# A change to a kernel

A Trainium2 kernel in raw Bass. Each change is traced through the code before it is run; then its result is given, and at the end why.

## The inputs

From the reference program:

~~~python
kernel_name = 'mk_seq_postln_d1_jaxref_r4_970e31'
~~~

The reference program's inputs, by name, type and shape:

~~~text
L0_attn_x: float32 [4, 1024, 256]
L0_attn_Wq: float32 [256, 16, 64]
L0_attn_bq: float32 [16, 64]
L0_attn_Wk: float32 [256, 16, 64]
L0_attn_bk: float32 [16, 64]
L0_attn_Wv: float32 [256, 16, 64]
L0_attn_bv: float32 [16, 64]
L0_attn_Wo: float32 [16, 64, 256]
L0_attn_bo: float32 [256]
L0_ffn_w_ln1: float32 [256]
L0_ffn_w_ln2: float32 [256]
L0_ffn_W_kvd: float32 [256, 64]
L0_ffn_W_qd: float32 [256, 64]
L0_ffn_W_ku: float32 [64, 128]
L0_ffn_W_qu: float32 [64, 128]
L0_ffn_W_vu: float32 [64, 256]
L0_ffn_W_ropeq: float32 [64, 128]
L0_ffn_W_ropek: float32 [256, 128]
L0_ffn_W_o: float32 [256, 256]
L0_ffn_Wg_s: float32 [256, 256]
L0_ffn_Wu_s: float32 [256, 256]
L0_ffn_Wd_s: float32 [256, 256]
L0_ffn_Wg_r: float32 [7, 256, 256]
L0_ffn_Wu_r: float32 [7, 256, 256]
L0_ffn_Wd_r: float32 [7, 256, 256]
L0_ffn_W_router: float32 [256, 7]
L0_ffn_routing_bias: float32 [7]
~~~

## The kernel

This version passes the check below. Parts that the changes do not touch are left out, as marked.

~~~python
from contextlib import ExitStack
import concourse.bass as bass
import concourse.mybir as mybir
import numpy as np
ALU = mybir.AluOpType
ACT = mybir.ActivationFunctionType
AX = mybir.AxisListType
F32 = mybir.dt.float32
# ... lines 9 to 14 stand in the diff
HALF = 512
NH = S // HALF
HEADS, HD = 16, 64
PAIRS = HEADS * HD // P
LN_EPS = 1e-5
Z_EPS = 1e-6
DMA = 16
def linear_attention(nc, x, Wq, bq, Wk, bk, Wv, bv, Wo, bo, x1):
    XW = D + 1
    STEPS = PAIRS + 3
    ring_x = []
    for s in range(STEPS):
        if s < PAIRS:
            ring_x.append(("kx", s))
        if s >= 3:
            ring_x.append(("m", s - 3))
    ring_x += [("out", t) for t in range(ST)]
    X_OF = {use: i for i, use in enumerate(ring_x)}
    XN = len(ring_x)
    XP = PAIRS
    TK = ST // 2
    KN = ST * NH
    AN = TK + KN
    assert XN % 2 == 0 and AN % 2 == 0 and XP % 2 == 0
    with ExitStack() as ctx:
        def sb(name, shape, dt=F32):
            return ctx.enter_context(nc.sbuf_tensor(name, shape, dt))
        def ps(name):
            return ctx.enter_context(nc.psum_tensor(name, [P, HALF], F32))
        def sem(name):
            return ctx.enter_context(nc.semaphore(name))
        wq_hi, wq_lo, wk_hi, wk_lo = (sb(n, [P, DC, HEADS * HD], F32R) for n in ("wq_hi", "wq_lo", "wk_hi", "wk_lo"))
        wv = sb("wv", [P, DC, HEADS * HD])
        wo = sb("wo", [P, PAIRS, D])
        ident = sb("ident1", [P, P])
        bq_c = sb("bq_c", [P, PAIRS])
        bq1_c = sb("bq1_c", [P, PAIRS])
        bv_c = sb("bv_c", [P, PAIRS])
        bk1 = sb("bk1", [P, HEADS * HD])
        bo_b = sb("bo_b", [P, D])
        neg1 = sb("neg1", [P, 1])
        bvwo = sb("bvwo", [P, PAIRS, D])
        xs = sb("xs", [P, ST, XW])
        xT_hi, xT_lo = sb("xT_hi", [P, DC, S], F32R), sb("xT_lo", [P, DC, S], F32R)
        qf = sb("qf", [P, PAIRS, S])
        kf = sb("kf", [P, ST, HEADS * HD])
        wq, wk = qf[:, 0:DC, :], kf[:, 0:DC, :]
        ke, ku = sb("ke", [P, 4, HALF]), sb("ku", [P, 4, HALF])
        qe, qu = ke, ku
        kx = sb("kx", [P, PAIRS, XW])
        kxT = sb("kxT", [P, 2, DC, P])
        kvT = sb("kvT", [P, 2, P])
        mm = kx[:, :, 0:D]
        ksb = sb("ksb", [P, PAIRS, 32])
        den = sb("den", [P, HALF // 2])
        z = sb("z", [P, HALF // 2])
        z_hi = sb("z_hi", [P, HALF // 2], F32R)
        zc = sb("zc", [P, HALF // 2], F32R)
        lo_rows = sb("lo_rows", [P, 1])
        pick = sb("pick", [P, PAIRS, 4, P], F32R)
        res = sb("res", [P, ST, D])
        h = res
        bvr = res[:, 0:4, :].rearrange("p s (a d) -> p (s a) d", d=P)
        bst = sb("bst", [P, ST, 6])
        mv = sb("mv", [P, ST, 2])
        ve, rstd, mhalf = sb("ve", [P, ST]), sb("rstd", [P, ST]), sb("mhalf", [P, ST])
        eps = sb("eps", [P, ST])
        psA = [ps(f"psA{i}") for i in range(2)]
        psQ = [ps(f"psQ{i}") for i in range(2)]
        psX = [ps(f"psX{i}") for i in range(2)]
        psT, psV = ps("psT"), ps("psV")
        k_in, q_in, o_in = sem("k_in"), sem("q_in"), sem("o_in")
        x_in = sem("x_in")
        r_in = sem("r_in")
        st_done = sem("st_done")
        const_ready, pick_step = sem("const_ready"), sem("pick_step")
# ... lines 91 to 134 left out
        def _(pool):
            pool.memset(ident[:], 0.0).then_inc(const_ready, 1)
# ... lines 137 to 144 left out
            pool.affine_select(out=ident[:], in_=ident[:], compare_op=ALU.not_equal, fill=1.0, base=0,
# ... lines 146 to 151 left out
            for part in range(2):
                for i in range(2):
                    cols = pick[:, :, :, HD * i:HD * i + HD]
                    pool.wait_ge(pick_step, 6 + 2 * part + i)
                    pool.affine_select(out=cols, in_=cols, compare_op=ALU.not_equal, fill=1.0, base=-(HEADS * part + i),
                                       pattern=[[-2, PAIRS], [-32, 4], [0, HD]], channel_multiplier=1).then_inc(pick_step, 1)
            pool.wait_ge(o_in, 4 * DMA)
            def batch(b, last):
                pool.wait_ge(r_in, b * DMA + DMA)
                pool.tensor_tensor(res[:], res[:], bo_b[:].unsqueeze(1).broadcast_to([P, ST, D]),
                                   ALU.add).then_inc(r_ready, 1)
                pool.wait_ge(mv_ready, b * ST + ST)
                pool.tensor_tensor(ve[:], mv[:, :, 1], eps[:], ALU.add).then_inc(rs_step, 1)
# ... lines 165 to 170 left out
        def _(act):
            act.sem_inc(q_free, 2)
            def k_exp(b):
                for n in range(KN):
                    act.wait_ge(a_used, b * AN + (TK + n + 1))
                    nc.scalar.activation(ke[:, n % 4, :], ku[:, n % 4, :], ACT.Exp, bias=neg1[:]).then_inc(e_ready, 1)
                    if isinstance(b, int) and b == 0 and n == KN // 2:
# ... lines 178 to 216 left out
        def _(dve):
            dve.sem_inc(qe_free, 4)
            def turned_x(b):
                for n in range(TK):
                    dve.wait_ge(a_ready, b * AN + (n + 1))
                    cols, src = slice(n * 256, (n + 1) * 256), psA[n % 2][:].rearrange("p (c t) -> p c t", c=DC)
# ... lines 223 to 227 left out
            dve.tensor_scalar(bk1[:], bk1[:], 1.0, None, ALU.add).then_inc(bias_ready, 1)
# ... lines 229 to 231 left out
            def other_weights():
                dve.wait_ge(w_hi_ready, 2)
                dve.tensor_tensor(wq_lo[:], wq, wq_hi[:], ALU.subtract).then_inc(w_lo_ready, 1)
                dve.tensor_scalar(bq1_c[:], bq_c[:], 1.0, None, ALU.add).then_inc(bias_ready, 1)
# ... lines 236 to 246 left out
            def k_features(b, z_of=None):
# ... lines 248 to 254 left out
                for n in range(KN):
# ... lines 256 to 259 left out
                    dve.tensor_tensor(ku[:, n % 4, :], psA[(TK + n) % 2][:], bk1[:, cols], ALU.add).then_inc(a_used, 1)
# ... lines 261 to 271 left out
            def batch(b, last):
# ... lines 273 to 277 left out
                for i, (what, p) in enumerate(ring_x[:2 * PAIRS]):
# ... lines 279 to 281 left out
                    else:
                        dve.scalar_tensor_tensor(mm[:, p, :], bvwo[:, p, :], kx[:, p, D:XW], psX[i % 2][:, 0:D],
                                                 ALU.mult, ALU.add).then_inc(x_used, 1)
# ... lines 285 to 288 left out
                dve.tensor_scalar(den[:], psV[:, 0:HALF // 2], Z_EPS, None, ALU.add).then_inc(z_step, 1)
# ... lines 290 to 294 left out
                dve.scalar_tensor_tensor(zc[:], z_hi[:].bitcast(F32), lo_rows[:], z[:], ALU.mult, ALU.add).then_inc(zc_ready, 1)
# ... lines 296 to 304 left out
                for t in range(ST + 2):
                    if t < ST:
                        i = X_OF[("out", t)]
                        dve.wait_ge(x_ready, b * XN + (XP + i + 1))
                        dve.tensor_tensor(h[:, t, :], psX[i % 2][:, 0:D], res[:, t, :], ALU.add).then_inc(x_used, 1)
# ... lines 310 to 328 left out
        def _(pe):
# ... lines 330 to 336 left out
            def turn_x(b, first, pairs=range(TK)):
                pe.wait_ge(x_in, b * DMA + DMA)
                for n in pairs:
                    if not (first and n < 2):
                        pe.wait_ge(a_used, b * AN + (n - 1))
                    for c in range(DC):
                        for j in range(2):
                            at = (c * 2 + j) * P
                            last = pe.transpose(psA[n % 2][:, at:at + P], xs[:, 2 * n + j, c * P:(c + 1) * P], ident[:])
# ... lines 346 to 356 left out
            def k_product(b, z_of=None):
                for n in range(KN):
# ... lines 359 to 361 left out
                    product(psA[(TK + n) % 2][:], lambda c: xT_hi[:, c, tok], lambda c: xT_lo[:, c, tok],
# ... lines 363 to 374 left out
            def batch(b, last_batch):
# ... lines 376 to 382 left out
                for s in range(STEPS):
# ... lines 384 to 390 left out
                    if 0 <= s - 1 < PAIRS:
# ... lines 392 to 395 left out
                        for c in range(DC):
                            last = pe.transpose(psT[:, c * P:(c + 1) * P], kx[:, p, c * P:(c + 1) * P], ident[:])
# ... lines 398 to 446 left out
QK_ROWS = 96
RMS_EPS = 1e-5
VW = 32
def latent_projections(nc, x1, w_ln1, W_kvd, W_qd, W_ku, W_qu, W_vu, W_ropeq, W_ropek, rope, qp, kp, v_dram):
# ... lines 451 to 454 left out
    with ExitStack() as ctx:
        def sb(name, shape, dt=F32):
            return ctx.enter_context(nc.sbuf_tensor("lp_" + name, shape, dt))
        def sem(name):
            return ctx.enter_context(nc.semaphore("lp_" + name))
        ident = sb("ident2", [P, P])
# ... lines 461 to 475 left out
        part = sb("part", [P, 4, 3, S], BF16)
# ... lines 477 to 481 left out
        const_ready, w_ready = sem("const2_ready"), sem("w2_ready")
# ... lines 483 to 488 left out
        def _(sp):
# ... lines 490 to 507 left out
            def batch(b, last):
                def store(j):
# ... lines 510 to 512 left out
                    for i in range(3):
                        sp.dma_start(dst[b, i, rows, :], part[:, j, i, :]).then_inc(part_out[j], DMA)
# ... lines 515 to 531 left out
        def _(pool):
            pool.memset(w_v[:], 0.0).then_inc(const_ready, 1)
            pool.memset(w_up[:], 0.0).then_inc(const_ready, 1)
            pool.memset(ident[:], 0.0).then_inc(const_ready, 1)
# ... lines 536 to 541 left out
            pool.affine_select(out=ident[:], in_=ident[:], compare_op=ALU.not_equal, fill=1.0, base=0,
                               pattern=[[-1, P]], channel_multiplier=1).then_inc(const_ready, 1)
            def norm(b):
# ... lines 545 to 549 left out
                pool.tensor_tensor(rms[:], rms[:], eps[:], ALU.add).then_inc(rms_step, 1)
            def batch(b, last):
                for j in range(4):
# ... lines 553 to 555 left out
                    pool.tensor_tensor(part[:, j, 2, :], r1[:, j, :], part[:, j, 1, :], ALU.subtract).then_inc(l_ready, 1)
# ... lines 557 to 561 left out
        def _(act):
# ... lines 563 to 574 left out
            def high(b, j, src):
                act.wait_ge(part_out[j], b * PARTS + 1)
                nc.scalar.copy(part[:, j, 0, :], src).then_inc(h_ready, 1)
# ... lines 578 to 602 left out
        def _(dve):
# ... lines 604 to 618 left out
            def normalise(b):
# ... lines 620 to 622 left out
                if not (isinstance(b, int) and b == 0):
# ... lines 624 to 627 left out
            def rotate(b, i, use):
# ... lines 629 to 635 left out
                dve.tensor_tensor(rot[:, i, :], t1[:], t2[:], ALU.add).then_inc(rot_ready, 1)
            def split(b, j, src, rel):
                dve.wait_ge(h_ready, b * 4 + (j + 1))
                dve.wait_ge(part_out[j], b * PARTS + 1)
                dve.tensor_tensor(r1[:, j, :], src, part[:, j, 0, :], ALU.subtract).then_inc(rel, 1)
            def middle(b, j):
                dve.tensor_copy(part[:, j, 1, :], r1[:, j, :]).then_inc(m_ready, 1)
# ... lines 643 to 646 left out
                middle(b, K)
                split(b, KR, rot[:, 0, :], r1_ready)
                dve.wait_ge(r1_ready, b * 2 + 1)
                middle(b, KR)
                if not last:
                    normalise(b + 1)
                split(b, Q, ring[NOPEQ % 3][:], dve_rel)
                dve.wait_ge(dve_rel, b * 4 + 4)
                middle(b, Q)
                rotate(b, 1, ROPEQ)
                split(b, QR, rot[:, 1, :], r1_ready)
                dve.wait_ge(r1_ready, b * 2 + 2)
                middle(b, QR)
            with dve.Fori(0, B - 1) as b:
                batch(b, False)
            batch(B - 1, True)
        @block.tensor
        def _(pe):
            pe.wait_ge(const_ready, 9)
            def transposes(b, first):
                pe.wait_ge(xn_ready, b * ST + ST)
                for i in range(2):
                    if not first:
                        if i == 0:
                            pe.wait_ge(act_rel, (b - 1) * 5 + 5)
                        else:
                            pe.wait_ge(dve_rel, (b - 1) * 4 + 4)
                    for c in range(DC):
                        for s in range(4):
                            at = c * HALF + s * P
                            last = pe.transpose(ring[(TR0 + i) % 3][:, at:at + P], xn[:, 4 * i + s, c * P:(c + 1) * P], ident[:])
                    last.then_inc(pe_done, 1)
            transposes(0, True)
            pe.wait_ge(w_ready, 7)
            def project(use, pairs):
                for h in range(NH):
                    cols = slice(h * HALF, (h + 1) * HALF)
                    for i, (w, src) in enumerate(pairs):
                        last = pe.matmul(ring[3 if use == LATENT else use % 3][:, cols], w, src[:, cols], start=i == 0, stop=i == len(pairs) - 1)
                last.then_inc(pe_done, 1)
            def batch(b, last_batch):
                pe.wait_ge(act_rel, b * 5 + 2)
                project(LATENT, [(w_lat[:, c, :], xT[:, c, :]) for c in range(DC)])
                project(ROPEK, [(w_rk[:, c, :], xT[:, c, :]) for c in range(DC)])
                pe.wait_ge(act_rel, b * 5 + 3)
                project(NOPEK, [(w_up[:, 0, :], lat[:])])
                for i in range(2):
                    if i == 0:
                        pe.wait_ge(dve_rel, b * 4 + 1)
                    if i == 1:
                        pe.wait_ge(dve_rel, b * 4 + 2)
                    for s in range(4):
                        at = (4 * i + s) * P
                        last = pe.matmul(ring[(VAL0 + i) % 3][:, s * D:(s + 1) * D], lat[:, at:at + P], w_v[:],
                                         start=s % 2 == 0, stop=s % 2 == 1, skip_group_check=True)
                    last.then_inc(pe_done, 1)
                pe.wait_ge(dve_rel, b * 4 + 3)
                project(NOPEQ, [(w_up[:, 1, :], lat[:])])
                pe.wait_ge(act_rel, b * 5 + 4)
                project(ROPEQ, [(w_up[:, 2, :], lat[:])])
                if not last_batch:
                    transposes(b + 1, False)
            with pe.Fori(0, B - 1) as b:
                batch(b, False)
            batch(B - 1, True)
def rope_table():
    inv = (1.0 / np.float32(10000.0) ** (np.arange(0, ROPE_W, 2, dtype=np.float32) / np.float32(ROPE_W))).astype(np.float32)
    angle = np.arange(S, dtype=np.float32)[None, :] * np.concatenate([inv, inv])[:, None]
    sign = np.where(np.arange(ROPE_W) < ROPE_W // 2, -1, 1).astype(np.float32)[:, None]
    return np.stack([np.cos(angle), np.sin(angle) * sign]).astype(np.float32)
GH = 4
NG = MH // GH
HI, MID, LO = range(3)
ROWS = QK_ROWS + 3
# ... lines 721 to 726 stand in the diff
    LOAD = 7 * DMA
    def at(b, g, per, n):
        return b * (NG * per) + (g * per + n)
    with ExitStack() as ctx:
        def sb(name, shape, dt=F32):
            return ctx.enter_context(nc.sbuf_tensor("sm_" + name, shape, dt))
        def sem(name):
            return ctx.enter_context(nc.semaphore("sm_" + name))
        qs = [sb(f"qs{i}", [ROWS, GH, S], BF16) for i in range(NG)]
        ks = [sb(f"ks{i}", [ROWS, GH, S], BF16) for i in range(NG)]
# ... lines 737 to 743 stand in the diff
        mx = [sb(f"mx{i}", [P, 2, ST, GH]) for i in range(2)]
        neg = [sb(f"neg{i}", [P, GH * ST]) for i in range(2)]
        rem = [sb(f"rem{i}", [P, GH * ST]) for i in range(2)]
        nb = [sb(f"nb{i}", [P, 3, GH * ST], BF16) for i in range(2)]
        mt = [sb(f"mt{i}", [QK_ROWS, P], BF16) for i in range(2)]
        yb = [sb(f"yb{i}", [P, HALF]) for i in range(2)]
        psA = [ctx.enter_context(nc.psum_tensor(f"sm_psMax{i}", [P, 2, HALF], F32)) for i in range(2)]
        psB = [ctx.enter_context(nc.psum_tensor(f"sm_psS{i}", [P, HALF], F32)) for i in range(3)]
        psO = ctx.enter_context(nc.psum_tensor("psO", [P, HALF], F32))
        psM = psA[0]
        load_in = [sem(f"load_in{i}") for i in range(NG)]
        m_in = sem("m_in")
        clear_ready, cleared = sem("clear_ready"), sem("cleared")
        y_out = [sem(f"y_out{i}") for i in range(2)]
        const_ready, ones_ready = sem("const3_ready"), sem("ones_ready")
        max_ready, max_used = sem("max_ready"), sem("max_used")
        mx_ready, neg_step = sem("mx_ready"), sem("neg_step")
        mt_ready, mt_copied = sem("mt_ready"), sem("mt_copied")
        s_ready, e_ready = sem("s_ready"), sem("exp_ready")
        y_turn = sem("y_turn")
        pv_done, y_copied = sem("pv_done"), sem("y_copied")
        block = ctx.enter_context(nc.Block())
        @block.sync
        def _(sp):
            for i in range(2):
                sp.sem_inc(y_out[i], 1)
            def load(b, g):
                b, g = (b, g) if g < NG else (b + 1, g - NG)
                def rows(src, part, n, same):
                    f = src[b, part].rearrange("(d h) t -> d h t", h=MH)[:, GH * g:GH * g + GH, :]
                    if n == 1:
                        return f.rearrange("d h t -> d (h t)")
                    if same:
                        return f.rearrange("d h t -> d (h t)").unsqueeze(0).broadcast_to([n, MHD, GH * S])
                    return src[b, part:part + n].rearrange("c (d h) t -> c d h t", h=MH)[:, :, GH * g:GH * g + GH, :]\
                        .rearrange("c d h t -> c d (h t)")
                for dst, src, same in ((qs[g], qp, True), (ks[g], kp, False)):
                    for lo, n, part in ((0, 3, HI), (48, 2, MID if same else HI), (80, 1, LO if same else HI)):
                        sp.dma_start(dst[lo:lo + 16 * n].rearrange("p h t -> p (h t)"),
                                     rows(src, part, n, same)).then_inc(load_in[g], DMA)
                sp.dma_start(vp[g][:], v_dram[b].rearrange("(i t) c -> t i c", t=P)[
                    :, :, g * GH * VW:(g + 1) * GH * VW]).then_inc(load_in[g], DMA)
            def store_maxima(b, g):
                sp.wait_ge(mt_copied, at(b, g, 1, 2))
                dst, src = qs[(g + 1) % NG], mt[(g + 1) % 2]
                for part in range(3):
                    sp.dma_start(dst[QK_ROWS + part:QK_ROWS + part + 1].rearrange("p h (i t) -> p (h i) t", t=P),
                                 src[part * 32:(part + 1) * 32, :]).then_inc(m_in, DMA)
            def store_y(b, g, qh):
                sp.wait_ge(y_copied, at(b, g, 2, qh + 1))
                sp.sem_inc(y_turn, 1)
                sp.dma_start(y_dram[b, qh, g], yb[qh][:]).then_inc(y_out[qh], DMA)
            for g in range(3):
                load(0, g)
            store_maxima(0, -1)
            def group(b, g, last):
                if not (last and g == NG - 1):
                    sp.wait_ge(pv_done, at(b, g, SN, 3))
                if not (last and g > 0):
                    load(b, g + 3)
                store_y(b, g, 0)
                if not (last and g == NG - 1):
                    store_maxima(b, g)
                store_y(b, g, 1)
            with sp.Fori(0, B - 1) as b:
                for g in range(NG):
                    group(b, g, False)
            sp.wait_ge(clear_ready, 1)
            for rows in slots:
                n_rows = rows.shape[0] // P
                sp.dma_start(rows.rearrange("(n p) d -> p n d", p=P),
                             clear[:].unsqueeze(1).broadcast_to([P, n_rows, D])).then_inc(cleared, DMA)
            for g in range(NG):
                group(B - 1, g, True)
            for i in range(2):
                sp.wait_ge(y_out[i], B * NG * DMA + 1)
            sp.wait_ge(cleared, len(slots) * DMA)
        @block.gpsimd
        def _(pool):
            pool.memset(clear[:], 0.0).then_inc(clear_ready, 1)
            pool.memset(zero[:], 0.0).then_inc(const_ready, 1)
            pool.memset(ident[:], 0.0).then_inc(const_ready, 1)
            pool.memset(mask[:], 0.0).then_inc(const_ready, 1)
            pool.memset(mask_t[:], 0.0).then_inc(const_ready, 1)
# ... lines 828 to 834 stand in the diff
            pool.wait_ge(const_ready, 7)
            for i in range(NG):
                pool.memset(ks[i][QK_ROWS:ROWS], 1.0).then_inc(ones_ready, 1)
                pool.wait_ge(ones_ready, i + 1)
            def negate(b, g, par):
                def done(n):
                    return at(b, g, 5, n)
                pool.wait_ge(mx_ready, at(b, g, 1, 1))
                pool.tensor_tensor(neg[par][:].rearrange("p (j i) -> p j i", j=GH), zero[:].rearrange("p (j i) -> p j i", j=GH),
                                   mx[par][:, 0].rearrange("p i j -> p j i"), ALU.subtract).then_inc(neg_step, 1)
                pool.wait_ge(neg_step, done(1))
                pool.tensor_tensor(nb[par][:, HI], neg[par][:], zero[:], ALU.add).then_inc(neg_step, 1)
                pool.wait_ge(neg_step, done(2))
                pool.tensor_tensor(rem[par][:], neg[par][:], nb[par][:, HI], ALU.subtract).then_inc(neg_step, 1)
                pool.wait_ge(neg_step, done(3))
                pool.tensor_tensor(nb[par][:, MID], rem[par][:], zero[:], ALU.add).then_inc(neg_step, 1)
                pool.wait_ge(neg_step, done(4))
                pool.tensor_tensor(nb[par][:, LO], rem[par][:], nb[par][:, MID], ALU.subtract).then_inc(neg_step, 1)
            negate(0, 0, 0)
            def group(b, g, last):
                if not (last and g == NG - 1):
                    negate(b, g + 1, (g + 1) % 2)
            with pool.Fori(0, B - 1) as b:
                for g in range(NG):
                    group(b, g, False)
            for g in range(NG):
                group(B - 1, g, True)
        @block.vector
        def _(dve):
            dve.sem_inc(max_used, 2)
            def unit(b, g, u):
                g, par = g, g % 2
                i, jj, part = Y_UNITS[u]
                if u == 0 and not (isinstance(b, int) and b == 0 and g < 2):
# ... lines 869 to 876 stand in the diff
                                      ALU.max).then_inc(mx_ready, 1)
            for u in range(UN):
                unit(0, 0, u)
            for u in range(UN // 2):
                unit(0, 1, u)
            def group(b, g, last):
                for k in range(SN):
                    ahead, us = (1, (12 + 2 * k, 13 + 2 * k)) if k < 6 else (2, (2 * k - 12, 2 * k - 11))
                    if not (last and g + ahead >= NG):
                        for u in us:
                            unit(b, g + ahead, u)
            with dve.Fori(0, B - 1) as b:
                for g in range(NG):
                    group(b, g, False)
            for g in range(NG):
                group(B - 1, g, True)
        @block.scalar
        def _(act):
            act.sem_inc(e_ready, 3)
            def copy_maxima(b, g):
                par = (g + 1) % 2
                act.wait_ge(mt_ready, at(b, g, 1, 2))
                nc.scalar.copy(mt[par][:], psM[0:QK_ROWS, 0, 0:P]).then_inc(mt_copied, 1)
            def copy_y(b, g, qh):
                act.wait_ge(pv_done, at(b, g, SN, (SN if qh else 4) + 3))
                act.wait_ge(y_out[qh], at(b, g, DMA, 1))
                nc.scalar.copy(yb[qh][:], psO[:]).then_inc(y_copied, 1)
            copy_maxima(0, -1)
            def group(b, g, first, last):
                for k, (qh, i) in enumerate(Y_STEPS):
                    q0 = max(HALF * qh, P * i)
                    n = HALF * (qh + 1) - q0
                    if k == 9 and not (last and g == NG - 1):
                        copy_maxima(b, g)
                    for j in range(GH):
                        act.wait_ge(s_ready, at(b, g, EN, k * GH + j + 1))
                        if j == 0:
                            act.wait_ge(pv_done, at(b, g, SN, k + 1))
                        nc.scalar.activation(pt[k % 3][:, j, 0:n], psB[(k * GH + j) % 3][:, 0:n], ACT.Exp).then_inc(e_ready, 1)
                        if j == 1 and k == 1 and not (first and g == 0):
                            copy_y(b, g - 1, 1)
                        if j == 1 and k == 5:
                            copy_y(b, g, 0)
            for g in range(NG):
                group(0, g, True, False)
            with act.Fori(1, B - 1) as b:
                for g in range(NG):
                    group(b, g, False, False)
            for g in range(NG):
                group(B - 1, g, False, True)
            copy_y(B - 1, NG - 1, 1)
        @block.tensor
        def _(pe):
            pe.sem_inc(pv_done, 3)
            pe.wait_ge(const_ready, 7)
            def unit(b, g, u):
                i, jj, part = Y_UNITS[u]
                if u == 0:
                    over = g // NG
                    pe.wait_ge(load_in[g % NG], (b + over) * LOAD + LOAD)
                diagonal = part == i // 4
                w = P * (i + 1) - HALF * part if diagonal else HALF
                q, kk = qs[g % NG], ks[g % NG]
                pe.wait_ge(max_used, at(b, g, UN, u + 1))
                if u == 6 and not (isinstance(b, int) and b == 0 and g == 0):
                    pe.wait_ge(mt_copied, at(b, g - 2, 1, 2))
# ... lines 943 to 951 stand in the diff
                pe.wait_ge(neg_step, at(b, g, 5, 10))
                if not (isinstance(b, int) and b == 0 and g == -1):
                    pe.wait_ge(mt_copied, at(b, g, 1, 1))
                if g < 0:
                    pe.wait_ge(max_used, at(b, 1, UN, 7))
                elif last and g + 2 >= NG:
                    pe.wait_ge(max_used, at(b, NG - 1, UN, UN + 1))
                else:
                    pe.wait_ge(max_used, at(b, g + 2, UN, 7))
                pe.matmul(psM[0:QK_ROWS, 0, 0:P], nb[par][:].rearrange("p c n -> p (c n)"), ident[:],
                          start=True, stop=True).then_inc(mt_ready, 1)
            for u in range(UN):
                unit(0, 0, u)
            for u in range(UN // 2):
                if u == 6:
                    transpose_maxima(0, -1)
                unit(0, 1, u)
            pe.wait_ge(ones_ready, NG)
            def weighted_sum(b, g, k):
                qh, i = Y_STEPS[k]
                q0 = max(HALF * qh, P * i)
                n = HALF * (qh + 1) - q0
                pe.wait_ge(e_ready, at(b, g, EN, (k + 1) * GH + 3))
                if i == 0 and not (isinstance(b, int) and b == 0 and g == 0 and qh == 0):
                    pe.wait_ge(y_copied, at(b, g, 2, qh))
                for j in range(GH):
                    last = pe.matmul(psO[VW * j:VW * (j + 1), q0 - HALF * qh:HALF], vp[g % NG][:, i, VW * j:VW * (j + 1)],
                                     pt[k % 3][:, j, 0:n], start=i == 0, stop=i == 4 * qh + 3)
                last.then_inc(pv_done, 1)
            def group(b, g, first, last):
                for k, (qh, i) in enumerate(Y_STEPS):
                    q0 = max(HALF * qh, P * i)
                    n = HALF * (qh + 1) - q0
                    if k == 0:
                        pe.wait_ge(m_in, at(b, g, 3 * DMA, 3 * DMA))
                    ahead, us = (1, (12 + 2 * k, 13 + 2 * k)) if k < 6 else (2, (2 * k - 12, 2 * k - 11))
                    for j in range(GH):
                        pe.wait_ge(e_ready, at(b, g, EN, k * GH + j + 1))
                        diagonal = i // 4 == qh
                        done = pe.matmul(psB[(k * GH + j) % 3][:, 0:n], ks[g][:, j, i * P:(i + 1) * P], qs[g][:, j, q0:q0 + n],
                                         start=True, stop=not diagonal)
                        if diagonal:
                            done = pe.matmul(psB[(k * GH + j) % 3][:, 0:P], ident[:], mask_t[:], start=False, stop=True)
                        done.then_inc(s_ready, 1)
                        if j % 2 == 1 and not (last and g + ahead >= NG):
                            unit(b, g + ahead, us[j // 2])
                    if k == 9 - 1 and not (last and g == NG - 1):
                        transpose_maxima(b, g, last)
                    if k >= 1:
                        weighted_sum(b, g, k - 1)
                    elif not (first and g == 0):
                        weighted_sum(b if g > 0 else b - 1, g - 1 if g > 0 else NG - 1, SN - 1)
            for g in range(NG):
                group(0, g, True, False)
            with pe.Fori(1, B - 1) as b:
                for g in range(NG):
                    group(b, g, False, False)
            for g in range(NG):
                group(B - 1, g, False, True)
            weighted_sum(B - 1, NG - 1, SN - 1)
NBLK = B * NH
TT = HALF // P
NCOL = NBLK * TT
ER = 7
NE = ER + 1
TOPK = 2
WGT, WUP, WDN = range(3)
GROUP_COLS = ((0, 16), (16, NCOL))
GROUP_TILES = tuple(TOPK * (hi - lo) + ER - 1 for lo, hi in GROUP_COLS)
GROUP_FIRST = (0, GROUP_TILES[0])
# ... lines 1022 to 1028 stand in the diff
        def sb(name, shape, dt=F32):
            return ctx.enter_context(nc.sbuf_tensor("rt_" + name, shape, dt))
        def ps(name):
            return ctx.enter_context(nc.psum_tensor("rt_" + name, [P, HALF], F32))
        def sem(name):
            return ctx.enter_context(nc.semaphore("rt_" + name))
        ident = sb("ident4", [P, P])
        wo = sb("wo4", [P, DC, D])
        wr = sb("wr", [P, DC, ER])
        wr2 = sb("wr2", [P, DC, ER])
        ln2 = sb("ln2", [P, DC])
        rb = sb("rb", [P, ER])
        rank = sb("rank", [P, NCOL, ER])
        half, inv_d, eps = sb("half4", [P, TT]), sb("inv_d4", [P, TT]), sb("eps4", [P, TT])
        tri, ones = sb("tri", [P, P], BF16), sb("ones4", [P, P], BF16)
        below = sb("below", [P, ER, ER])
        yT = sb("yT", [P, NG, HALF])
        x1b = sb("x1b", [P, TT, D])
        rden = sb("rden", [P, TT, MH])
        yn = sb("yn", [P, TT, D])
        ynT = sb("ynT", [P, DC, HALF])
        x2s = sb("x2s", [P, TT, D])
        ssq, rms, rn = sb("ssq4", [P, TT]), sb("rms4", [P, TT]), sb("rn4", [P, TT])
        xnT = sb("xnT4", [P, DC, HALF])
        w_raw = sb("w_raw", [P, 2, 3, DC, D])
        logit = sb("logit", [P, NCOL, ER])
        late = yn[:].rearrange("p s d -> p (s d)")
        prob, tie, hot1, hot2 = (late[:, i * NCOL * ER:(i + 1) * NCOL * ER].rearrange("p (s e) -> p s e", e=ER) for i in range(4))
        top1, top2, pick, total = (sb(n, [P, NCOL]) for n in ("top1", "top2", "pick", "total"))
        both = sb("both", [P, NCOL, ER], BF16)
        count = sb("count", [P, NG2, ER], BF16)
        n_tiles, base, ends, base_slot = (sb(n, [P, NG2, ER]) for n in ("n_tiles", "base", "ends", "base_slot"))
        after = ynT[:].rearrange("p c t -> p (c t)")
        lower = after[:, 640:640 + NG2 * ER * ER].rearrange("p (g e f) -> p g e f", g=NG2, e=ER)
        slot = after[:, 768:768 + TOPK * NCOL].rearrange("p (k s) -> p k s", k=TOPK)
        past = after[0:1, 0:NTILE * ER].rearrange("p (j e) -> p j e", e=ER)
        tile_f = after[0:1, 896:896 + NTILE]
        psY, psT, psW = ([ps(f"{n}{i}") for i in range(2)] for n in ("psY", "psT4", "psW"))
        psL = ps("psL")
        w_in, y_in, x1_in = sem("w4_in"), sem("y_in"), sem("x1b_in")
        const_ready = sem("const4_ready")
        y_ready, y_used, t_ready, t_used = sem("yT_ready"), sem("yT_used"), sem("t4_ready"), sem("t4_used")
        den_ready = sem("den_ready")
        o_ready, x2_ready, sq_ready = sem("o4_ready"), sem("x2_ready"), sem("sq4_ready")
        rms_step, rn_ready, xn_ready = sem("rms4_step"), sem("rn4_ready"), sem("xn4_ready")
        sum_ready = sem("sum_ready")
        raw_in = [sem(f"raw_in{i}") for i in range(2)]
        wr_ready, raw_scaled, w_hi_ready, w_lo_ready = (sem(n) for n in ("wr_ready", "raw_scaled", "w4_hi_ready", "w4_lo_ready"))
        l_ready, l_used, chain = sem("l4_ready"), sem("l4_used"), sem("router_step")
        p_ready, turn = sem("prob_ready"), sem("turn4")
        rank_ready, map_ready = sem("rank_ready"), sem("map_ready")
        block = ctx.enter_context(nc.Block())
        def rows(t_dram, t):
            return t_dram.rearrange("b (h s p) d -> (b h) p s d", h=NH, p=P)[t]
        @block.sync
        def _(sp):
            def load_w(e):
                i = e % 2
                if e >= 2:
                    sp.wait_ge(w_lo_ready, 2 * (e - 1))
                for j, (w_s, w_r) in enumerate(((Wg_s, Wg_r), (Wu_s, Wu_r), (Wd_s, Wd_r))):
                    w = w_s if e == 0 else w_r[e - 1]
                    sp.dma_start(w_raw[:, i, j], w.rearrange("(c p) n -> p c n", p=P)).then_inc(raw_in[i], DMA)
            def load_y(t):
                sp.wait_ge(y_ready, t * TT)
                sp.dma_start(yT[:], y_dram.rearrange("b h g p t -> (b h) p g t")[t]).then_inc(y_in, DMA)
            sp.dma_start(yT[:], y_dram.rearrange("b h g p t -> (b h) p g t")[0]).then_inc(y_in, DMA)
            sp.dma_start(x1b[:], rows(x1, 0)).then_inc(x1_in, DMA)
            sp.dma_start(wo[:], W_o.rearrange("(c p) n -> p c n", p=P)).then_inc(w_in, DMA)
            sp.dma_start(wr[:], W_router.rearrange("(c p) n -> p c n", p=P)).then_inc(w_in, DMA)
            sp.dma_start(ln2[:], w_ln2.rearrange("(c p) -> p c", p=P), allow_slow_non_contiguous=True).then_inc(w_in, DMA)
            sp.dma_start(rb[:], routing_bias.partition_broadcast(P)).then_inc(w_in, DMA)
            load_w(0)
            load_y(1)
            load_w(1)
# ... lines 1104 to 1112 left out
        def _(pool):
            pool.memset(ident[:], 0.0).then_inc(const_ready, 1)
# ... lines 1115 to 1123 left out
            pool.affine_select(out=ident[:], in_=ident[:], compare_op=ALU.not_equal, fill=1.0, base=0,
                               pattern=[[-1, P]], channel_multiplier=1).then_inc(const_ready, 1)
            pool.affine_select(out=tri[:], in_=tri[:], compare_op=ALU.is_gt, fill=0.0, base=0,
                               pattern=[[1, P]], channel_multiplier=-1).then_inc(const_ready, 1)
            pool.affine_select(out=below[:], in_=below[:], compare_op=ALU.is_gt, fill=0.0, base=0,
# ... lines 1129 to 1140 left out
            for t in range(NBLK):
# ... lines 1142 to 1146 left out
                pool.tensor_tensor(rms[:], rms[:], eps[:], ALU.add).then_inc(rms_step, 1)
# ... lines 1148 to 1183 left out
        def _(dve):
# ... lines 1185 to 1196 left out
            def second(t):
                dve.wait_ge(x1_in, t * DMA + DMA)
                for s in range(TT):
                    dve.wait_ge(o_ready, t * 2 + (s // 2 + 1))
                    dve.tensor_tensor(x2s[:, s, :], psW[s // 2][:, (s % 2) * D:(s % 2 + 1) * D], x1b[:, s, :],
                                      ALU.add).then_inc(x2_ready, 1)
            def sum_x(t):
                dve.wait_ge(x2_ready, t * TT + TT)
                dve.tensor_tensor(acc[:, t * TT:(t + 1) * TT, :], x2s[:], x1b[:], ALU.add).then_inc(sum_ready, 1)
# ... lines 1206 to 1211 left out
            def logits(t):
                dve.wait_ge(l_ready, t + 1)
                dve.tensor_tensor(logit[:, t * TT:(t + 1) * TT, :], psL[:, 0:8 * TT].rearrange("p (s e) -> p s e", e=8)[:, :, 0:ER],
                                  rb[:].unsqueeze(1).broadcast_to([P, TT, ER]), ALU.add).then_inc(l_used, 1)
# ... lines 1216 to 1233 left out
            for top, hot in ((top1, hot1), (top2, hot2)):
                then(dve.tensor_reduce(top[:], prob, AX.X, ALU.max))
                then(dve.tensor_tensor(tie, prob, wide(top), ALU.is_equal))
                then(dve.tensor_tensor(tie, tie, rank[:], ALU.mult))
                then(dve.tensor_reduce(pick[:], tie, AX.X, ALU.max))
                then(dve.tensor_tensor(hot, tie, wide(pick), ALU.is_equal))
                if hot is hot1:
                    then(dve.scalar_tensor_tensor(prob, hot, -2.0, prob, ALU.mult, ALU.add))
            then(dve.tensor_tensor(both[:], hot1, hot2, ALU.add))
            for g, (lo, hi) in enumerate(GROUP_COLS):
                then(dve.tensor_reduce(n_tiles[:, g, :], both[:, lo:hi, :].rearrange("p s e -> p e s"), AX.X, ALU.add))
            dve.tensor_copy(count[:], n_tiles[:]).then_inc(map_ready, 1)
            dve.tensor_tensor(total[:], top1[:], top2[:], ALU.add).then_inc(map_ready, 1)
# ... lines 1247 to 1253 left out
            then(dve.tensor_scalar(n_tiles[:], counts, 1.0 / P, 63.5 / P, ALU.mult, ALU.add))
            then(dve.tensor_scalar(n_tiles[:], n_tiles[:], ROUND, -ROUND, ALU.add, ALU.add))
            then(dve.tensor_tensor(lower, n_tiles[:].unsqueeze(2).broadcast_to([P, NG2, ER, ER]),
                                   below[:].unsqueeze(1).broadcast_to([P, NG2, ER, ER]), ALU.mult))
            then(dve.tensor_reduce(base[:], lower, AX.X, ALU.add))
            then(dve.tensor_scalar(base_slot[:], base[:], float(P), None, ALU.mult))
            for g, (lo, hi) in enumerate(GROUP_COLS):
                then(dve.tensor_tensor(tie[:, lo:hi, :], psW[0][:, lo * ER:hi * ER].rearrange("p (s e) -> p s e", e=ER),
                                       base_slot[:, g, :].unsqueeze(1).broadcast_to([P, hi - lo, ER]), ALU.add))
            then(dve.tensor_tensor(hot1, hot1, tie, ALU.mult))
            then(dve.tensor_reduce(slot[:, 0, :], hot1, AX.X, ALU.add))
            then(dve.tensor_tensor(hot2, hot2, tie, ALU.mult))
            then(dve.tensor_reduce(slot[:, 1, :], hot2, AX.X, ALU.add))
            then(dve.tensor_copy(idx[:], slot))
            then(dve.tensor_tensor(ends[:], base[:], n_tiles[:], ALU.add))
# ... lines 1269 to 1272 left out
            then(dve.tensor_reduce(tile_f, past, AX.X, ALU.add))
            then(dve.tensor_scalar(tile_e[:], tile_f, float(ER - 1), None, ALU.min))
        @block.tensor
        def _(pe):
            pe.wait_ge(const_ready, 10 + ER)
            def turn(dst, src):
                for c in range(DC):
                    for a in range(2):
                        at = c * 256 + a * P
                        last = pe.transpose(dst[:, at:at + P], src[:, a, c * P:(c + 1) * P], ident[:])
                last.then_inc(t_ready, 1)
            def outputs(t):
                pe.wait_ge(y_in, t * DMA + DMA)
                for s in range(TT):
                    if t >= 1 or s >= 2:
                        pe.wait_ge(y_used, t * TT + (s - 1))
                    for g in range(NG):
                        last = pe.transpose(psY[s % 2][:, g * P:(g + 1) * P], yT[:, g, s * P:(s + 1) * P], ident[:])
# ... lines 1291 to 1345 left out
def experts(nc, slots, y_slots, wgu_hi, wgu_lo, wd, xn_all, acc, sw, idx, tile_e, out):
# ... lines 1347 to 1353 left out
    with ExitStack() as ctx:
        def sb(name, shape, dt=F32):
            return ctx.enter_context(nc.sbuf_tensor("ex_" + name, shape, dt))
        def ps(name):
            return ctx.enter_context(nc.psum_tensor("ex_" + name, [P, HALF], F32))
        def sem(name):
            return ctx.enter_context(nc.semaphore("ex_" + name))
        ident = sb("ident", [P, P])
# ... lines 1362 to 1380 left out
        const_ready = sem("const_ready")
# ... lines 1382 to 1421 left out
        def _(pool):
            pool.memset(ident[:], 0.0).then_inc(const_ready, 1)
# ... lines 1424 to 1427 left out
            pool.affine_select(out=ident[:], in_=ident[:], compare_op=ALU.not_equal, fill=1.0, base=0,
# ... lines 1429 to 1447 left out
            def rsqrt(t):
                pool.wait_ge(mv_ready, t * TT + TT)
                cols = slice(t * TT, (t + 1) * TT)
                pool.tensor_tensor(ve[:, cols], mv[:, cols, 1], eps[:], ALU.add).then_inc(rs_step, 1)
# ... lines 1452 to 1505 left out
        def _(dve):
# ... lines 1507 to 1523 left out
            def shared_low(n, s):
                dve.wait_ge(d_ready, n + 1)
                dve.tensor_tensor(acc[:, s, :], psD[n % 2][:, D:HALF], acc[:, s, :], ALU.add).then_inc(acc_half, 1)
            def shared_high(n, s):
                dve.wait_ge(acc_half, s + 1)
                dve.tensor_tensor(acc[:, s, :], psD[n % 2][:, 0:D], acc[:, s, :], ALU.add).then_inc(d_used, 1)
            def rows_out(n):
# ... lines 1531 to 1534 left out
                dve.tensor_tensor(y[:, j % YRING, :], psD[n % 2][:, 0:D], dl[:, n % 2, :], ALU.add).then_inc(d_used, 1)
            def mix(s, k):
# ... lines 1537 to 1542 left out
                dve.scalar_tensor_tensor(acc[:, s, :], yg[:, i % GRING, :], sw[:, k, s:s + 1], acc[:, s, :],
                                         ALU.mult, ALU.add).then_inc(mixed if k else mix_half, 1)
# ... lines 1545 to 1580 left out
        def _(pe):
            pe.wait_ge(const_ready, 5)
            picked = {}
            def turn_x(n):
# ... lines 1585 to 1592 left out
                for c in range(DC):
                    last = pe.transpose(psX[n % 2][:, c * P:(c + 1) * P], src[:, c * P:(c + 1) * P], ident[:])
# ... lines 1595 to 1614 left out
            def turn_h(n):
# ... lines 1616 to 1618 left out
                for c in range(DC):
                    last = pe.transpose(psH[n % 2][:, c * P:(c + 1) * P], h[:, n % 2, c * P:(c + 1) * P], ident[:])
# ... lines 1621 to 1644 left out
def layer(nc, out, rope, x, Wq, bq, Wk, bk, Wv, bv, Wo, bo, w_ln1, w_ln2, W_kvd, W_qd, W_ku, W_qu, W_vu,
          W_ropeq, W_ropek, W_o, Wg_s, Wu_s, Wd_s, Wg_r, Wu_r, Wd_r, W_router, routing_bias):
    def scratch(name, shape, dt=F32):
        return nc.dram_tensor(name, shape, dt, kind="Internal").ap()
# ... lines 1649 to 1656 left out
    with ExitStack() as ctx:
        def sb(name, shape, dt=F32):
            return ctx.enter_context(nc.sbuf_tensor(name, shape, dt))
        wgu_hi, wgu_lo = (sb(f"gate_up_{part}", [P, NE, DC, 2, D], F32R) for part in ("hi", "lo"))
        wd = sb("down_parts", [P, NE, DC, 2, D], F32R)
        xn_all, acc = sb("x2_norm", [P, NCOL, D]), sb("sums", [P, NCOL, D])
        sw, idx = sb("shares", [P, TOPK, NCOL]), sb("slot_of", [P, TOPK, NCOL], U32)
        tile_e = sb("tile_expert", [1, NTILE], I32)
# ... lines 1665 to 1683 left out
        args.append(nc.dram_tensor(name, a.shape, mybir.dt.from_np(a.dtype), kind="ExternalInput").ap())
# ... lines 1685 to 1687 left out
~~~

## The check

Each version is built for the chip and then run in the instruction-level simulator with its race detector on. The run must end, and the outputs must be finite and agree with the reference within bounds. A version can fail by a data race, a semaphore race, a deadlock, NaN or inf, wrong values, a read of memory that it has not written, or a refusal by the build. The simulator fills memory that was never written with NaN and refuses most reads of bytes that still belong to an earlier tile.

## Change 1, to the kernel above

~~~diff
--- before.py
+++ after.py
@@ -9,6 +9,7 @@
 BF16 = mybir.dt.bfloat16
 F32R = mybir.dt.float32r
 P = 128
+U32, I32 = mybir.dt.uint32, mybir.dt.int32
 B, S, D = 4, 1024, 256
 DC = D // P
 ST = S // P
@@ -721,6 +722,7 @@
 NEG = -3.0e38
 Y_UNITS = [(i, jj, part) for i in range(ST) for part in range(i // 4 + 1) for jj in range(GH // 2)]
 Y_STEPS = [(0, i) for i in range(4)] + [(1, i) for i in range(ST)]
+LOWEST = -3.0e38
 def softmax_attention(nc, qp, kp, v_dram, y_dram, slots):
     UN, SN = len(Y_UNITS), len(Y_STEPS)
     EN = SN * GH
@@ -737,7 +739,8 @@
         vp = [sb(f"vp{i}", [P, ST, GH * VW]) for i in range(NG)]
         pt = [sb(f"pt{i}", [P, GH, HALF]) for i in range(3)]
         ident = sb("ident3", [P, P], BF16)
-        mask = sb("mask", [P, P], BF16)
+        mask = sb("mask", [P, HALF])
+        met = sb("met", [1, UN])
         mask_t = sb("mask_t", [P, P], BF16)
         zero = sb("zero", [P, GH * ST])
         clear = sb("clear", [P, D])
@@ -828,7 +831,7 @@
             pool.wait_ge(const_ready, 4)
             pool.affine_select(out=ident[:], in_=ident[:], compare_op=ALU.not_equal, fill=1.0, base=0,
                                pattern=[[-1, P]], channel_multiplier=1).then_inc(const_ready, 1)
-            pool.affine_select(out=mask[:], in_=mask[:], compare_op=ALU.is_ge, fill=NEG, base=0,
+            pool.affine_select(out=mask[:, HALF - P:], in_=mask[:, HALF - P:], compare_op=ALU.is_ge, fill=NEG, base=0,
                                pattern=[[-1, P]], channel_multiplier=1).then_inc(const_ready, 1)
             pool.affine_select(out=mask_t[:], in_=mask_t[:], compare_op=ALU.is_ge, fill=NEG, base=0,
                                pattern=[[1, P]], channel_multiplier=-1).then_inc(const_ready, 1)
@@ -869,8 +872,17 @@
                     dve.wait_ge(neg_step, at(b, g - 2, 5, 1))
                 w = P * (i + 1) - HALF * part if part == i // 4 else HALF
                 dve.wait_ge(max_ready, at(b, g, UN, u + 1))
-                dve.tensor_reduce(mx[par][:, part, i, 2 * jj:2 * jj + 2], psA[u % 2][:, :, 0:w],
-                                  AX.X, ALU.max).then_inc(max_used, 1)
+                if part == i // 4:
+                    if u == 0 and g == 0 and isinstance(b, int) and b == 0:
+                        dve.wait_ge(const_ready, 7)
+                    dve.tensor_copy(met[:, u:u + 1], psA[u % 2][0:1, 0, 0:1])
+                    for a in range(2):
+                        last = dve.tensor_tensor_reduce(psA[u % 2][:, a, 0:w], psA[u % 2][:, a, 0:w], mask[:, HALF - w:HALF], 1.0, LOWEST,
+                                                        ALU.add, ALU.max, mx[par][:, part, i, 2 * jj + a:2 * jj + a + 1])
+                    last.then_inc(max_used, 1)
+                else:
+                    dve.tensor_reduce(mx[par][:, part, i, 2 * jj:2 * jj + 2], psA[u % 2][:, :, 0:w],
+                                      AX.X, ALU.max).then_inc(max_used, 1)
                 if u == UN - 1:
                     dve.wait_ge(max_used, at(b, g, UN, UN + 2))
                     dve.tensor_tensor(mx[par][:, 0, 4:ST], mx[par][:, 0, 4:ST], mx[par][:, 1, 4:ST],
@@ -943,9 +955,7 @@
                 for a in range(2):
                     j = 2 * jj + a
                     last = pe.matmul(psA[u % 2][:, a, 0:w], q[0:QK_ROWS, j, i * P:(i + 1) * P],
-                                     kk[0:QK_ROWS, j, part * HALF:part * HALF + w], start=True, stop=not diagonal)
-                    if diagonal:
-                        last = pe.matmul(psA[u % 2][:, a, w - P:w], ident[:], mask[:], start=False, stop=True)
+                                     kk[0:QK_ROWS, j, part * HALF:part * HALF + w], start=True, stop=True)
                 last.then_inc(max_ready, 1)
             def transpose_maxima(b, g, last=False):
                 par = (g + 1) % 2
@@ -1022,7 +1032,6 @@
 NG2 = len(GROUP_COLS)
 NTILE = sum(GROUP_TILES)
 ROUND = float(1 << 23)
-U32, I32 = mybir.dt.uint32, mybir.dt.int32
 def output_and_router(nc, y_dram, x1, W_o, w_ln2, W_router, routing_bias,
                       Wg_s, Wu_s, Wd_s, Wg_r, Wu_r, Wd_r, wgu_hi, wgu_lo, wd, xn_all, acc, sw, idx, tile_e):
     with ExitStack() as ctx:
~~~

### Trace

1. Hunks in order.
 - `U32, I32` move to the top of the file; the old definition near `ROUND` goes.
 - `LOWEST = -3.0e38` is added beside `NEG`.
 - `mask` goes from `[P, P]` BF16 to `[P, HALF]` F32, and `met` `[1, UN]` F32 is new.
 - The Pool `affine_select` on `mask` now addresses `mask[:, HALF - P:]`.
 - DVE `unit`: diagonal units get a one-time `const_ready` wait, a `tensor_copy` into `met`, two `tensor_tensor_reduce` over `psA[u % 2]` and `mask`, and one `max_used` increment. Other units keep `tensor_reduce`.
 - PE `unit`: the masking matmul goes, and the score matmul always has `stop=True`.

2. Names. `U32, I32` use `mybir`, imported above, and every user comes later in the file. `LOWEST` is at module level before `softmax_attention`. Both close.

3. Who else reads `mask`? Outside Pool's own select, the printed readers were only the removed PE matmul. PE still multiplies `ident[:], mask_t[:]`, both BF16 and both unchanged. No BF16 stationary operand is paired with an F32 moving one.

4. Mask contents. `pool.memset(mask[:], 0.0)` zeroes all 512 columns. After `wait_ge(const_ready, 4)` the select rewrites columns 384..511: with pattern `[[-1, P]]` and multiplier 1, zero stays where p - t >= 0 and NEG is filled elsewhere. The pattern has 128 elements, as the slice has. For u=0 (i=0, part 0), w=128 and the slice is `mask[:, 384:512]`. For i=3, w=512 and the slice is the whole tile, with its triangle over score columns 384..511. For i=5, part=1, w=128*6-512=256 and the slice is 256:512, with its triangle on columns 128..255. The old matmul added the triangle at `w - P:w`, the same columns. The masks agree.

5. Is the mask written before DVE reads it? Four memsets (zero, ident, mask, mask_t) and three selects give seven increments. The first DVE call is `unit(0, 0, 0)`, where u == 0, g == 0 and b is the integer 0, and i=0 makes it diagonal, so `dve.wait_ge(const_ready, 7)` is issued. No later printed line writes `mask`. Later DVE reads follow that wait in the DVE queue, the Fori ones included. Pool needs nothing from DVE to reach 7, so there is no cycle.

6. Operand legality. `in0` is in PSUM and `in1` in SBUF. The Trainium skill's PSUM page allows a VectorE instruction one tensor input from PSUM, and there is only one. The output is F32 in PSUM, so the 4-byte write rule holds. Only one SBUF tensor input exists, so the differing-quadrant hang has no A instruction. All tensors start at partition 0. `mx[par][:, part, i, 2 * jj + a:...+1]` reduces to `[P, 1]`, one value for each partition. Input, mask and output are all `[P, w]`.

7. Does writing over the input harm it? The output AP equals `in0` exactly, element for element. With a PSUM operand no 2-port mode can engage, so no second port overwrites a half not yet read. The overwritten scores are not read again: PE's next use of the bank starts with `start=True`. The `has_written` bits are unaffected by DVE writes, and `start=True` clears and overwrites.

8. Values. Each element becomes (score + mask) * 1.0, and the maximum starts at -3.0e38. Row p of the diagonal block has t = 0..p unmasked, so at least one true score enters. Score plus -3.0e38 stays inside the fp32 range for ordinary scores. No NaN enters, since PE writes all w columns of both halves before `max_ready`. The result matches the old maximum up to rounding.

9. PSUM handover. `psA[u % 2]` is `[P, 2, HALF]`: two banks, one for each a. PE waits `max_used` >= u+1 for unit u, and `sem_inc(max_used, 2)` makes that units 0..u-2 complete. Unit 2 waits for 3, which unit 0's single increment supplies. It sits on the a=1 instruction; does it cover a=0 and the copy? They precede it on DVE, whose queue the Trainium skill gives as strict FIFO, and its VectorE page says the pipe drains after each op before the next op starts. So bank 0's read and write are over when a=1 completes. DVE touches `psA[0]` while PE fills `psA[1]`: different banks, as before.

10. Counts. Units: i=0..3 give two each, i=4..7 four each, so UN = 24. Each unit still gives one `max_used`, diagonal or not. PE still gives one `max_ready`, because `last` is the a=1 matmul in every case. The middle unit u=12 (i=5, part 0) takes the else branch, one increment; u=23 (i=7, part 1, jj=1) is diagonal, one increment. `wait_ge(max_used, at(b, g, UN, UN + 2))` is still met exactly.

11. Same-engine hazards. Does the `tensor_tensor` over `mx` at u=23 read a late accumulator? It waits for all 24 units; the a=1 write of u=23 carries the increment, and the a=0 write has one whole DVE op behind it. The Trainium skill warns that the drain alone does not protect a directly following reader; here there is both an intervening op and a wait. The copy reads `psA[0:1, 0, 0:1]` just before a=0 overwrites that word. That is write after read, in queue order, and the reader streams its one element long before the eight-stage pipe of the next op can write. The `max_used` increments of earlier units also separate successive writers of one `met` column: PE waits on them before the `max_ready` that lets DVE go on. Nothing reads `met`.

12. `mx` reuse across parity. At u == 0 the printed `dve.wait_ge(neg_step, at(b, g - 2, 5, 1))` stands before both branches, so Pool's read of the old `mx[par]` ends before the new accumulators write. Pool's read of the new one follows `mx_ready`.

13. `psM = psA[0]`. The transpose waits for `max_used` 7 of the later group, meaning units 0..4 are complete, so the new in-place write of u=4 is over. Unit 6 waits for `mt_copied`. The new DVE writes fall in the same interval as the old reads.

14. Space. `mask` grows by 1792 bytes and `met` adds 96 bytes per partition. The stage's own printed tensors come to roughly 112 KiB and what lives beside them is left out; the growth is small.

15. Weighing. No count, mask column or lifetime fails. The riskiest new access is the a=0 in-place write of PSUM, which has no increment of its own; it is closed by `last.then_inc(max_used, 1)` on the following op of an in-order engine. What remains is whether the detector credits that order and whether the builder accepts these `tensor_tensor_reduce` operands; no printed line speaks against either. The forecast is a pass.

Verdict before the run: it passes the check (chance of passing: 73 in 100).

### Result

The version failed with a data race.

~~~text
RaceCondition: Single-core race (core 0)
WRITE(sm_psMax0) without proper synchronization with prior op READ(sm_psMax0) which is DVE instruction #618, but this WRITE is only synchronized with DVE instructions through #617.
Prior Instruction I-3722 : DVE TensorCopy wait:S[sm_const3_ready]>=7 out=[dt.float32@sm_met_set:[[24, 1], [1, 1]]] in=[dt.float32@sm_psMax0_set:[[1024, 1], [1, 1]]] 
Current Instruction I-3723 : DVE TENSOR_TENSOR_REDUCE_ADD_MAX out=[dt.float32@sm_psMax0_set:[[1024, 128], [1, 128]], dt.float32@sm_mx0_set:[[64, 128], [1, 1]]] in=[dt.float32@sm_psMax0_set:[[1024, 128], [1, 128]], dt.float32@sm_mask_set+384:[[512, 128], [1, 128]], -300000000000000000000000000000000000000, 1] isa_opcode=174 verify=True op_name=TENSOR_TENSOR_REDUCE_ADD_MAX rd1_en=True subdim=0 shape=CustomDveShape.TTSS imm2=0.0 row=1 perf_max=0 stateful=False 
~~~

## Trying a fix

The prior READ, I-3722 (DVE #618), is the added `tensor_copy` of `psA[u % 2][0:1, 0, 0:1]` into `met`; its `sm_const3_ready` >= 7 places it in unit u = 0. The WRITE, I-3723, is the a=0 `tensor_tensor_reduce`, whose output covers 128 columns of the same bank, including that word. The copy has no increment and no wait follows it, so the write is ordered only through #617. Step 11 named this pair but wrongly accepted queue order as enough. Every diagonal unit repeats it. A repair must order the read before the write or remove one of them. Nothing reads `met`, so the copy line itself is the fault: dropping it and its tile needs no new semaphore. The in-place reductions use different banks for a=0 and a=1 and different `mx` columns, and have no such slip.

~~~diff
--- before.py
+++ after.py
@@ -741,5 +741,4 @@
         ident = sb("ident3", [P, P], BF16)
         mask = sb("mask", [P, HALF])
-        met = sb("met", [1, UN])
         mask_t = sb("mask_t", [P, P], BF16)
         zero = sb("zero", [P, GH * ST])
@@ -876,5 +875,4 @@
                     if u == 0 and g == 0 and isinstance(b, int) and b == 0:
                         dve.wait_ge(const_ready, 7)
-                    dve.tensor_copy(met[:, u:u + 1], psA[u % 2][0:1, 0, 0:1])
                     for a in range(2):
                         last = dve.tensor_tensor_reduce(psA[u % 2][:, a, 0:w], psA[u % 2][:, a, 0:w], mask[:, HALF - w:HALF], 1.0, LOWEST,
~~~

Without the copy, no separate read of the scores precedes the in-place write. The `max_ready` and `const_ready` waits still stand before the first reduction, and the single `max_used` increment on a=1 keeps every count. Space shrinks by `met`. The remaining risks are that a=0 has no increment of its own, and that the reduction now follows a wait directly, which the failed run never exercised. Both look small, so a pass is likely. Chance of passing: 85 in 100.

The patched version passed the check.

The run confirms that dropping the copy clears the race and that the reduction may follow a wait directly; the patched version was not run on a chip. The fault is cured: the conflicting read no longer exists, and no order is added. What goes is the `met` record, which no line reads. No other printed place needs mending. The run did not test removal of the tile apart from removal of the copy.

## Why change 1 failed

The rule comes from the message: queue order alone does not count as synchronization between a Vector engine read and a later overlapping Vector engine write. Before the change the Vector engine only read `psA[u % 2]`; the next writer was PE, held back by `max_used`.

On a chip the printed code bounds the damage: `met` has no reader and the copy wrote nothing else, so even a wrongly timed read could not alter an output. `PSUM_COLLISION` is reported for two engines, or for two TensorE writes from different row tiles; this pair is neither. The stale reads measured on the VectorE page are reads after a write; this pair is a write after a read. The failure is the checker's objection; chip behaviour was not run.

The trace in hindsight. Step 11 closed the pair with a timing argument: "the reader streams its one element long before the eight-stage pipe of the next op can write." That stood in for a semaphore. The gap was visible beforehand, because neither an increment nor a wait stands between the copy and the a=0 line. Whether the detector credits queue order was left open in step 15, although it decided this pair.

Step 9 also overstated the drain. The VectorE page calls it a start-to-start gap, not a visibility fence, and says that a next op that is not held starts earlier, so "over when a=1 completes" did not follow from it. The patched version keeps the a=0/a=1 structure with one increment, so the simulator accepts it; that settles nothing about the chip. Step 15 ranked the a=0 write as riskiest for lacking an increment of its own and missed the read directly before it. Steps 4, 5, 10 and 13 hold.

To carry over. When a change adds a read before an overlapping write on the Vector engine, check that either a semaphore increment, on the read or on a later compute instruction of that engine, and a wait for it, or an explicit drain, come before the write; queue order does not satisfy this race detector, even when the value read is never used.
